# A change to a kernel

A Trainium2 kernel in raw Bass. Each change is traced through the code before it is run; then its result is given, and at the end why.

## The inputs

From the reference program:

~~~python
kernel_name = 'mk_gnn_resnorm_d1_gnn_r8_4d5555'
~~~

The reference program's inputs, by name, type and shape:

~~~text
x: float32 [12500, 128]
src: int32 [200000]
dst: int32 [200000]
edge_type_9: int32 [200000]
L0_gnn_W_msg: float32 [128, 128]
L0_gnn_b_msg: float32 [128]
L0_gnn_edge_embed: float32 [9, 128]
L0_gnn_W_ih: float32 [384, 128]
L0_gnn_W_hh: float32 [384, 128]
L0_gnn_b_ih: float32 [384]
L0_gnn_b_hh: float32 [384]
~~~

## The kernel

This version passes the check below. Parts that the changes do not touch are left out, as marked.

~~~python
import math
import concourse.bass as bass
from concourse import mybir
from contextlib import ExitStack
N, H, E, NT = 12500, 128, 200000, 9
P = 128
G = 4
TILES = 1564
ND = 3328
BN = 256
FB = 128
RUN = 16
NQ = ND // FB
CB0 = ND // BN
MOST = 4
HI = 98
HC = NT + HI
TAIL = N - (HI - 1) * P
SPREAD = math.sqrt(E * math.sqrt(ND / N) * (1 - math.sqrt(ND / N)))
T0 = int((E * math.sqrt(ND / N) - 4.5 * SPREAD) // (G * P)) * G
TC = int((E * math.sqrt(ND / N) + 4.5 * SPREAD) // P) + 2
NG = TILES - T0
GROUPS = NG // G
EP = TILES * P
W = 96
NB = 3
RING = 17
OB = 4
KB = 3 * OB
ROUNDS = TILES // RING
GP = 256
R = 4 * BN
NBLK = (N + BN - 1) // BN
ACC = N + 100
DUMP = N
TW = (G - 1) * NT + P + 1
EPS = 1e-5
MARGIN = 100.0
PARTS = 49
XU = 4
UNITS = -(-HI // XU)
PRE = UNITS + 2
LEAD = 4
REST = 4
AHEAD = 3
SWITCH = 22
FIRST = 4
STEPS = (3, 4)
SHIFT = 3
TURN_AT = (15, 18)
XS = 3 * HI * H // 2
BW = HC * FB // 2
# ... lines 53 to 58 left out
ALU = mybir.AluOpType
ACT = mybir.ActivationFunctionType
AX = mybir.AxisListType.X
ET = mybir.EngineType
def place(rank):
    return N * (rank / E) ** 2
def width(g):
    r = min(E, T0 * P + 512 * (g + 1))
    nodes = 512 * 2.0 * N * r / (E * E)
    return min(W, 4 * math.ceil((nodes + 7.0 * math.sqrt(512.0) * nodes / 512 + 4) / 4))
def tiles_for(n, m):
    mean = E * (math.sqrt((n + m) / N) - math.sqrt(n / N))
    return math.ceil((mean + 5.5 * math.sqrt(mean) + 1) / P)
def windows_of(run):
    out, n = [], run * RUN
    while n < (run + 1) * RUN:
        m = max([1] + [k for k in range(2, MOST + 1) if n % RUN + k <= RUN and tiles_for(n, k) == 1])
        out.append((n, m, tiles_for(n, m)))
        n += m
    return out
def even_blocks():
    work = {r: sum(t for _, _, t in windows_of(r)) for r in range(ND // RUN)}
    blocks = [[] for _ in range(NQ)]
    for r in sorted(work, key=lambda r: -work[r]):
        room = [b for b in blocks if len(b) < FB // RUN]
        min(room, key=lambda b: sum(work[k] for k in b)).append(r)
    blocks.sort(key=lambda b: sum(work[k] for k in b))
    return [r for b in blocks[:1] + blocks[:0:-1] for r in b]
RUNS = even_blocks()
NODES = [r * RUN + k for r in RUNS for k in range(RUN)]
PLACE = {n: i for i, n in enumerate(NODES)}
DS = [(n, m, k, tiles) for r in RUNS for n, m, tiles in windows_of(r) for k in range(tiles)]
SLOTS_N = len(DS)
J = -(-SLOTS_N // P)
PIECES = [(0, 4), (4, 8), (8, J)]
TURNS = [(a, min(a + 4, J)) for a in range(0, J, 4)]
BANKS = ND // MOST
def pieces(e):
    n, m, _, _ = DS[e]
    out, d = [], 0
    while d < m:
        b, held = divmod(PLACE[n] + d, MOST)
        w = min(m - d, MOST - held)
        out.append((b, held, d, w))
        d += w
    return out
BANK_LAST = {b: e for e in range(SLOTS_N) for b, _, _, _ in pieces(e)}
def slot_table():
    thr = [float(n) for n, _, _, _ in DS] + [0.0] * (J * P - SLOTS_N)
    off = [float(P * k) for _, _, k, _ in DS] + [0.0] * (J * P - SLOTS_N)
    end = [float(n + m) if k == t - 1 else -1.0 for n, m, k, t in DS] + [-1.0] * (J * P - SLOTS_N)
    keys = [n * HC for n in thr]
    return [[t[j * P + p] for t in (thr, off, end, keys) for j in range(J)] for p in range(P)]
STAGES = ("cn", "hh", "ms", "ih", "rz", "t2", "th", "yt", "turn", "bn", "sd", "ln")
SLOTS = (("cn",), ("hh", "ms"), ("ih", "rz"), ("t2", "th", "zero"), ("yt",), (), (), ("turn",), ("bn",), ("sd", "ln"))
def dense_units():
    units = []
    for q in range(NQ + 1):
        own = [("B", i) for i, d in enumerate(DS) if PLACE[d[0]] // FB == q]
        parts = [("F", q - 1, f) for f in range(PARTS)] if q else []
        dve = sum(0.33 + 0.026 * DS[u[1]][1] for u in own)
        pe = sum(0.03 + 0.045 * DS[u[1]][1] for u in own) + 0.35 * len(parts)
        mixed = sorted([((k + 0.5) / len(own), u) for k, u in enumerate(own)] +
                       [((k + 0.5) / PARTS, u) for k, u in enumerate(parts)])
        span = max(dve / 0.67, pe / 0.70)
        units += [(span / len(mixed), u) for _, u in mixed]
        if q:
            units.append((0.0, ("C", q - 1)))
    return units
def schedule():
    units = dense_units()
    total = sum(w for w, _ in units)
    items, lb, ub, low, clear = [], [], [], ND, ND + R
    first, main = list(range(CB0)), list(range(CB0, NBLK))
    done, spent, active, late, added = 0, 0.0, [], None, 0
    def pick(g, top):
        if first and added >= 2 * (first[0] + 1):
            return first.pop(0)
        if main and (g >= GROUPS or top - MARGIN >= BN * (main[0] + 1)):
            return main.pop(0)
        return None
    def step(g, top):
        nonlocal done, low, clear
        out = []
        for a in list(active):
            slot = a.pop(0)
            for it in slot:
                if it[0] == "zero":
                    clear = max(clear, BN * (it[2] + 1) + R)
            out += slot
            if not a:
                active.remove(a)
        if late is None:
            free = not active
        else:
            free = len(active) < 2 and (not active or len(SLOTS) - len(active[-1]) >= SHIFT - 1)
        b = pick(g, top) if free else None
        if b is not None:
            slots = [[(s, done, b) for s in slot if s != "zero" or b >= CB0] for slot in SLOTS]
            if b >= CB0:
                low = BN * (b + 1)
                if b + 1 < NBLK and (BN * (b + 1) - ND) % R == 0:
                    slots[5].append(("wrap", b + 1))
            done += 1
            active.append(slots)
        return out
    for g in range(GROUPS):
        ub.append(float(clear - W))
        top = place(min(E, T0 * P + 512 * (g + 1)))
        assert top + MARGIN < clear - W
        chunks = [[("G", g)]]
        if not units and late is None and not first:
            late = done
        n = STEPS[late is not None]
        outs = [step(g, place(T0 * P + 512 * g)) for _ in range(n)]
        lb.append(float(low))
        while units and g >= LEAD and spent <= total * (g - LEAD) / (GROUPS - REST - LEAD):
            w, u = units.pop(0)
            spent += w
            chunks.append([u])
            if u[0] == "C":
                added += 1
        chunks[min(1, len(chunks) - 1)].append(("GA", g))
        for c in range(n):
            chunks[max(min(1, len(chunks) - 1), (len(chunks) * c) // n)].extend(outs[c])
        for c in chunks:
            items += c
    assert not units
    items.append(("end",))
    if late is None:
        late = done
    while active or first or main:
        items += step(GROUPS, N)
    return items, lb, ub, late
ITEMS, LB, UB, LATE = schedule()
WG = [width(g) for g in range(GROUPS)]
ORDER = [it[2] for it in ITEMS if it[0] == "hh"]
POS = {b: i for i, b in enumerate(ORDER)}
STORES = [BN // RUN if b < CB0 else 1 for b in ORDER]
def stored(i):
    return 16 * sum(STORES[:i + 1])
def updates_before():
    n, start, out = 0, 0, {}
    for it in ITEMS:
        if it[0] in ("G", "end"):
            start = n
        if it[0] in ("cn", "hh"):
            out[(it[0], it[1])] = start
        out[it] = n
        if it[0] == "wrap":
            start = n + 2
        n += {"GA": 1, "zero": 1, "wrap": 2}.get(it[0], 0)
    return out
BEFORE = updates_before()
def wing(i, slow):
    return 0 if slow or i < LATE else (i - LATE + 1) % 2
def before(i, slow):
    j = i - 1
    while j >= 0 and wing(j, slow) != wing(i, slow):
        j -= 1
    return j + 1
def loaded(i, slow):
    return sum(wing(j, slow) == wing(i, slow) for j in range(i + 1))
def table_of(i, slow):
    return 0 if not slow and ORDER[i] < CB0 else 1 + wing(i, slow)
def counted(i, slow):
    return sum(table_of(j, slow) > 0 for j in range(i + 1))
def gnn_kernel(nc, x, xT, srcT, dstT, typT, dstG, dstC, dstS, dstB, rec, srcA, typA, dstE, low, table,
               wmT, bmsg, emb, wihT, whhT, bih, bhh, out):
    ctx = ExitStack()
    with ctx:
        def sb(name, shape, dt=F32):
            return ctx.enter_context(nc.sbuf_tensor(name, shape, dt))
        def pb(name, shape):
            return ctx.enter_context(nc.psum_tensor(name, shape, F32))
        def sem(name):
            return ctx.enter_context(nc.semaphore(name))
# ... lines 236 to 238 left out
        bw = [mem[:, XS + 2 * (R + W) + k * BW:XS + 2 * (R + W) + (k + 1) * BW] for k in range(2)]
        Bb = [b.bitcast(F16).rearrange("p (h d) -> p h d", h=HC) for b in bw]
        whole = mem[:, 0:2 * ACC].rearrange("p (a n) -> p a n", a=2)
        recI = bw[1][:, 0:J * 3 * P].bitcast(I32).rearrange("p (j e c) -> p j e c", j=J, c=3)
# ... lines 243 to 245 left out
        at = [0]
        def early(n):
            at[0] += n
            assert at[0] <= BW
            return bw[0][:, at[0] - n:at[0]]
        pre = bw[0][:, 0:2 * J * P].bitcast(F16).rearrange("p (c j e) -> p c j e", c=4, j=J)
        gI = early(2 * G * P).bitcast(I32).rearrange("p (j e) -> p j e", j=2)
        coarseI = early(TC).bitcast(I32)
        dstI = early(NG).bitcast(I32)
        early(max(0, 2 * J * P - at[0]))
        hiI = bw[0][:, at[0]:at[0] + J * P].bitcast(I32).rearrange("p (j e) -> p j e", j=J)
        typI = early(NG).bitcast(I32)
        sortI = early(TILES + 1).bitcast(I32)
        gm = early(2 * GP).rearrange("p (a g) -> p a g", a=2)
        idx = sb("idx", [P, NG], I32)
        rel = sb("rel", [P, GROUPS, G], F16)
        typ = sb("typ", [P, NG], F16)
        prm = sb("prm", [P, 2, J * P, 2], F16)
        lo, key = (prm[:, c, :, :] for c in range(2))
        dtyp = sb("dtyp", [P, J * P], F16)
        words = prm[:, :, :, :].rearrange("p c n t -> p (c n t)").bitcast(F32)
        fineI = words[:, 0:J * P].bitcast(I32).rearrange("p (j e) -> p j e", j=J)
        one = sb("one", [P, 1])
        gbI = sb("gbI", [1, GROUPS], I32)
        vi = sb("vi", [1, 8])
        flag = sb("flag", [1, 1], I32)
        iota = sb("iota", [P, MOST * HC], F16)
        ident = sb("ident", [P, P])
        nid = sb("nid", [P, P], BF16)
        pid = sb("pid", [P, P], BF16)
        xg = sb("xg", [P, RING, 3 * H], BF16)
        ohs = sb("ohs", [P, AHEAD, G * W])
        lbF = ohs[0:1, :, :].rearrange("p a w -> p (a w)")[:, 0:3 * GROUPS]
        tohb = sb("tohb", [P, AHEAD, TW], BF16)
        ohk = sb("ohk", [P, KB, MOST * HC], BF16)
        junk = ohk[:, :, :].rearrange("p k n -> p (k n)")
        chk = junk[0:1, 0:6 * GROUPS].bitcast(F32)
        ohl = sb("ohl", [P, KB, P], BF16)
        head = ohl[:, :, :].rearrange("p k n -> p (k n)").bitcast(F32)
        tab = head[:, 0:4 * J]
        thr, off, end, keys = (tab[:, k * J:(k + 1) * J] for k in range(4))
        cnt1, cnt2, blkI, recP = (head[:, k * J:(k + 1) * J] for k in range(4, 8))
        blkI, recP = blkI.bitcast(I32), recP.bitcast(I32)
        badc = head[:, 8 * J:9 * J + 2]
        bmb = head[0:NT, 2 * H:3 * H]
        sel = sb("sel", [P, NT - 1 + P], BF16)
        tohs = sb("tohs", [P, NT])
        spare = sb("spare", [P, 1])
        mm = sb("mm", [P, 2, 2])
        wm = sb("wm", [P, H])
        em = sb("em", [NT, H])
        emc = sb("emc", [P, 2, H], F32R)
        cnts = sb("cnts", [P, 3, BN], F32R)
        wih = sb("wih", [P, 3 * H])
        whh = sb("whh", [P, 3 * H])
        bi = sb("bi", [P, 3])
        bh = sb("bh", [P, 3])
        bs = sb("bs", [P, 2])
        eps = sb("eps", [P, 1])
        xb = sb("xb", [P, BN])
        xbs = [xb[:, :], mem[:, 5 * BN:6 * BN]]
        arena = sb("arena", [P, 8 * BN])
        x1 = arena[:, :].rearrange("p (c n) -> p c n", c=4)
        temps = [arena[:, 0:5 * BN], mem[:, 0:5 * BN]]
        rzs = [a[:, 0:2 * BN].rearrange("p (a n) -> p a n", a=2) for a in temps]
        tns = [a[:, 2 * BN:4 * BN].rearrange("p (a n) -> p a n", a=2) for a in temps]
        yTs = [a[:, 4 * BN:5 * BN] for a in temps]
        yo = arena[:, 5 * BN:6 * BN].rearrange("p (s h) -> p s h", s=2)
        den = arena[:, 6 * BN:7 * BN]
        st = sb("st", [P, 2, 6])
        mv = sb("mv", [P, 2, 2])
        rs = sb("rs", [P, 2])
        sd = sb("sd", [P, 2])
        x_d = nc.dram_tensor("x_split", (N, 3 * H), BF16, kind="Internal").ap()
        g_d = nc.dram_tensor("g_scratch", (2 * GP,), F32, kind="Internal").ap()
        psb = pb("psb", [P, NB, 512])
        psf = pb("psf", [P, 2, 512])
        psg = pb("psg", [P, 512])
        pA = pb("pA", [P, 512])
        pB = pb("pB", [P, 512])
        xbank = [pA[:, :], pB[:, :], psf[:, 0, :], psf[:, 1, :]]
        banks = [(pA[:, :], pB[:, :]), (psb[:, 0, :], psb[:, 1, :])]
        g2 = psg[:, 0:2 * W].rearrange("p (a w) -> p a w", a=2)
        g2s = psg[:, 0:2 * P].rearrange("p (a w) -> p a w", a=2)
        names = ("s_idx s_gl s_dt s_tl s_lb s_w s_io s_id s_d s_mg s_sg s_bg s_fl s_tab s_dc s_so "
                 "s_blk s_ptr s_z s_bad s_sum s_prm s_tm s_te s_cp s_si s_st "
                 "s_cn s_used s_oh s_grp s_acc s_ok s_kd s_eb s_fd s_toh s_tr s_sl s_main "
                 "s_pm s_ms s_hh s_pg s_rz s_t2 s_n s_y s_pt s_mv s_sd s_ln s_xc s_p1 s_xe s_p2 s_xl s_xw s_nid s_o").split()
        S = {n: sem(n) for n in names}
        s_g = [sem(f"s_g{i}") for i in range(RING)]
        s_xd = [sem(f"s_xd{i}") for i in range(4)]
        s_fine = [sem(f"s_fine{i}") for i in range(len(PIECES))]
        s_rec = [sem(f"s_rec{i}") for i in range(len(PIECES))]
        s_x = [sem(f"s_x{i}") for i in range(2)]
        def xg32(slot):
            return xg[:, slot, 0:2 * H].bitcast(F32)
        def onehots(g):
            w = WG[g]
            f = ohs[:, g % AHEAD, 0:G * w]
            halves = f.bitcast(BF16).rearrange("p (g w k) -> p g w k", g=G, k=2)
            return f.rearrange("p (g w) -> p g w", g=G), halves[:, :, :, 1]
        def unit(u):
            return u * XU, min((u + 1) * XU, HI)
        def size(b):
            n = min(BN, N - b * BN)
            return b * BN, n, n // 2
        def read_flag(engine):
            return nc.values_load(flag[0:1, 0:1], engines=[engine], min_val=0, max_val=100,
                                  skip_runtime_bounds_check_because="a count of violated conditions")
        def store(sp, i):
            n0, n, q = size(ORDER[i])
            sp.wait_ge(S["s_ln"], i + 1)
            if ORDER[i] < CB0:
                for k in range(BN // RUN):
                    n, p = NODES[n0 + k * RUN], k * RUN // 2
                    sp.dma_start(out[n:n + RUN, :].rearrange("(p s) h -> p (s h)", s=2),
                                 yo[p:p + RUN // 2, :, :].rearrange("p s h -> p (s h)")).then_inc(S["s_o"], 16)
            else:
                sp.dma_start(out[n0:n0 + n, :].rearrange("(p s) h -> p (s h)", s=2),
                             yo[0:q, :, :].rearrange("p s h -> p (s h)")).then_inc(S["s_o"], 16)
        block = ctx.enter_context(nc.Block())
        @block.sync
        def _(sp):
            sp.dma_start(coarseI, dstC.partition_broadcast(P)).then_inc(S["s_dc"], 16)
            def load_x(u):
                if u >= 4:
                    sp.wait_ge(S["s_p1"], u - 3)
                h0, h1 = unit(u)
                full = min(h1, HI - 1)
                sp.dma_start(x1[:, u % 4, 0:(full - h0) * H].rearrange("p (h f) -> p h f", f=H),
                             x[h0 * P:full * P, :].rearrange("(h p) f -> p h f", p=P)).then_inc(s_xd[u % 4], 16)
                if full < h1:
                    sp.dma_start(x1[0:TAIL, u % 4, (full - h0) * H:(h1 - h0) * H],
                                 x[full * P:N, :]).then_inc(s_xd[u % 4], 16)
# ... lines 380 to 392 left out
            def split_out(u):
                h0, h1 = unit(u)
                full = min(h1, HI - 1)
                sp.wait_ge(S["s_xl"], u + 1)
                sp.dma_start(x_d[h0 * P:full * P, :].rearrange("(h p) f -> p h f", p=P),
                             xs[:, h0:full, :, :].rearrange("p h c f -> p h (c f)")).then_inc(S["s_xw"], 16)
                if full < h1:
                    sp.dma_start(x_d[full * P:N, :],
                                 xs[0:TAIL, full, :, :].rearrange("p c f -> p (c f)")).then_inc(S["s_xw"], 16)
            def finish(slow):
                for i, b in enumerate(ORDER):
                    n0, n, q = size(b)
                    w = wing(i, slow)
                    if before(i, slow):
                        sp.wait_ge(S["s_y"], before(i, slow))
                    elif w:
                        sp.wait_ge(S["s_fd"], NQ)
                    sp.dma_start(xbs[w][:, 0:n], xT[:, n0:n0 + n]).then_inc(s_x[w], 16)
                    if i >= LATE + 2:
# ... lines 412 to 426 left out
        def _(pool):
# ... lines 428 to 434 left out
            pool.memset(tohb[:, :, :], 0.0).then_inc(S["s_z"], 1)
            pool.memset(emc[:, :, :].bitcast(F32), 0.0).then_inc(S["s_z"], 1)
            pool.memset(cnts[:, :, :].bitcast(F32), 0.0).then_inc(S["s_z"], 1)
            pool.memset(sel[:, :], 0.0).then_inc(S["s_z"], 1)
# ... lines 439 to 441 left out
            def gather(p, split, idx=idx):
                if p >= RING:
                    pool.wait_ge(S["s_used"], p - RING + 1)
                pool.indirect_dma_start(
                    out=xg[:, p % RING, :] if split else xg32(p % RING), out_offset=None, in_=x_d if split else x,
                    in_offset=bass.IndirectOffsetOnAxis(ap=idx[:, p:p + 1], axis=0),
                ).then_inc(s_g[p % RING], 16)
# ... lines 449 to 466 left out
            with pool.If(bad == 0):
                pool.wait_ge(S["s_xw"], 16 * (UNITS + 1))
                for p in range(SWITCH * G, NG):
                    gather(p, True)
            with pool.Else():
                pool.wait_ge(S["s_si"], 16)
                for p in range(SWITCH * G, TILES):
                    gather(p, False, slow_idx)
        @block.vector
        def _(v):
            cnt = [0]
            def link(ins):
                cnt[0] += 1
                ins.then_inc(S["s_d"], 1)
                v.wait_ge(S["s_d"], cnt[0])
            def more(ins):
                cnt[0] += 1
                ins.then_inc(S["s_d"], 1)
            def settle():
                v.wait_ge(S["s_d"], cnt[0])
            v.wait_ge(S["s_id"], 2)
            v.tensor_scalar(pid[:, :], ident[:, :], 1.0, None, ALU.mult)
            v.tensor_scalar(nid[:, :], ident[:, :], -1.0, None, ALU.mult).then_inc(S["s_nid"], 1)
            more(v.memset(one[:, :], 1.0))
            more(v.memset(eps[:, :], EPS))
# ... lines 492 to 495 left out
            for j0, j1 in PIECES:
                for j in range(j0, j1):
                    more(v.tensor_scalar(junk[:, 0:TC], coarseI, thr[:, j:j + 1], None, ALU.is_lt, ALU.add,
                                         accum_out=cnt1[:, j:j + 1]))
                    settle()
                link(v.tensor_scalar(cnt1[:, j0:j1], cnt1[:, j0:j1], 1.0, 0.0, ALU.subtract, ALU.max))
                v.tensor_copy(blkI[:, j0:j1], cnt1[:, j0:j1]).then_inc(S["s_blk"], 1)
            def pointers(k):
                j0, j1 = PIECES[k]
                v.wait_ge(s_fine[k], 16 * (j1 - j0))
                for j in range(j0, j1):
                    more(v.tensor_scalar(junk[:, 0:P], fineI[:, j, :], thr[:, j:j + 1], None, ALU.is_lt, ALU.add,
                                         accum_out=cnt2[:, j:j + 1]))
                    settle()
                c1, c2 = cnt1[:, j0:j1], cnt2[:, j0:j1]
                link(v.scalar_tensor_tensor(out=c2, in0=c1, scalar=float(P), in1=c2, op0=ALU.mult, op1=ALU.add))
                link(v.tensor_tensor(c2, c2, off[:, j0:j1], ALU.add))
                v.tensor_scalar(recP[:, j0:j1], c2, 3.0, None, ALU.mult).then_inc(S["s_ptr"], 1)
            def dense_keys(k):
                j0, j1 = PIECES[k]
                srcs, dsts, typs = (recI[:, j0:j1, :, c] for c in range(3))
                high = hiI[:, j0:j1, :]
                low7, key0, kind0, base = (pre[:, c, j0:j1, :] for c in range(4))
                more(v.tensor_scalar(high, srcs, 7, None, ALU.arith_shift_right))
                more(v.scalar_tensor_tensor(out=base, in0=dsts, scalar=float(HC),
                                            in1=keys[:, j0:j1].unsqueeze(2).to_broadcast([P, j1 - j0, P]),
                                            op0=ALU.mult, op1=ALU.subtract))
                more(v.tensor_scalar(kind0, typs, 0.0, float(NT - 1), ALU.max, ALU.min))
                settle()
                more(v.scalar_tensor_tensor(out=low7, in0=high, scalar=float(-P), in1=srcs, op0=ALU.mult, op1=ALU.add))
                more(v.tensor_scalar(base, base, float(HC * (MOST + 1)), float(NT), ALU.min, ALU.add))
                settle()
                more(v.tensor_tensor(key0, base, high, ALU.add))
# ... lines 529 to 531 left out
            v.tensor_reduce(mm[:, 0, :], gI, AX, ALU.min)
            v.tensor_reduce(mm[:, 1, :], gI, AX, ALU.max).then_inc(S["s_mg"], 1)
            pointers(1)
            v.wait_ge(S["s_tl"], 16)
            more(v.tensor_scalar(typ[:, :], typI, 0.0, float(NT - 1), ALU.max, ALU.min))
            v.wait_ge(S["s_so"], 16)
            more(v.scalar_tensor_tensor(out=junk[:, 0:TILES], in0=sortI[:, 0:TILES], scalar=0.0,
                                        in1=sortI[:, 1:TILES + 1], op0=ALU.add, op1=ALU.is_gt,
                                        accum_out=badc[:, J:J + 1]))
            more(v.scalar_tensor_tensor(out=badc[:, J + 1:J + 2], in0=sortI[:, TILES - 1:TILES], scalar=float(ND),
                                        in1=sortI[:, 0:1], op0=ALU.max, op1=ALU.is_le))
            more(v.tensor_scalar(vi[:, 1:2], coarseI[0:1, T0:T0 + 1], float(ND), None, ALU.is_ge))
            more(v.tensor_scalar(vi[:, 2:3], coarseI[0:1, TC - 1:TC], float(ND), None, ALU.is_lt))
            settle()
            pointers(2)
            v.wait_ge(S["s_dt"], 16)
            v.wait_ge(S["s_bg"], 16)
            link(v.tensor_scalar(gm[:, 0, 0:GROUPS], gm[:, 0, 0:GROUPS], float(ND), None, ALU.max))
            link(v.tensor_tensor(rel[:, :, :], dstI.rearrange("p (g t) -> p g t", t=G),
                                 gm[:, 0, 0:GROUPS].unsqueeze(2).to_broadcast([P, GROUPS, G]), ALU.subtract))
            v.wait_ge(s_rec[0], 16 * (PIECES[0][1] - PIECES[0][0]))
            dense_keys(0)
            v.wait_ge(S["s_lb"], 16)
            g0 = gm[0:1, 0, 0:GROUPS]
            def part(t, k, n):
                return t[:, k * GROUPS:k * GROUPS + n]
            more(v.tensor_tensor(part(chk, 0, GROUPS), gm[0:1, 1, 0:GROUPS], g0, ALU.subtract))
            more(v.tensor_tensor(part(chk, 1, GROUPS), part(lbF, 0, GROUPS), g0, ALU.is_gt))
            more(v.tensor_tensor(part(chk, 2, GROUPS), part(lbF, 1, GROUPS), g0, ALU.is_lt))
            settle()
            link(v.tensor_tensor(part(chk, 0, GROUPS), part(chk, 0, GROUPS), part(lbF, 2, GROUPS), ALU.is_ge))
            link(v.tensor_reduce(vi[:, 0:1], chk, AX, ALU.add))
            v.wait_ge(s_rec[1], 16 * (PIECES[1][1] - PIECES[1][0]))
            dense_keys(1)
            over = chk[:, 0:GROUPS]
            fold = 1 << ((N - ND) // R).bit_length() - 1
            while fold:
                link(v.tensor_scalar(over, g0, float(ND + fold * R), float(fold * R), ALU.is_ge, ALU.mult))
                link(v.tensor_tensor(g0, g0, over, ALU.subtract))
                fold //= 2
            more(v.tensor_scalar(gbI[:, :], g0, float(ND), None, ALU.subtract))
            v.wait_ge(S["s_w"], 16 * 7)
            more(v.tensor_tensor(em[:, :], em[:, :], bmb, ALU.add))
            v.wait_ge(S["s_z"], 6)
            link(v.tensor_tensor(bs[:, :], bi[:, 0:2], bh[:, 0:2], ALU.add))
            link(v.tensor_scalar(emc[0:NT, 0, :], em[:, :], 1.0, None, ALU.mult))
            link(v.tensor_tensor(emc[0:NT, 1, :], em[:, :], emc[0:NT, 0, :].bitcast(F32), ALU.subtract))
            link(v.tensor_scalar(bs[:, 1:2], bs[:, 1:2], -1.0, None, ALU.mult))
            v.wait_ge(s_rec[2], 16 * (PIECES[2][1] - PIECES[2][0]))
            v.tensor_tensor(badc[:, 0:J], recI[:, :, P - 1, 1], end, ALU.is_lt).then_inc(S["s_bad"], 1)
            v.wait_ge(S["s_sum"], 1)
            link(v.tensor_reduce(vi[:, 3:4], psg[0:1, 2 * P:2 * P + J + 2], AX, ALU.add))
            link(v.tensor_reduce(vi[:, 4:5], vi[:, 0:4], AX, ALU.add))
            v.tensor_scalar(flag[:, :], vi[:, 4:5], 100.0, None, ALU.min).then_inc(S["s_fl"], 1)
            dense_keys(2)
            v.wait_ge(S["s_io"], 1)
            v.wait_ge(S["s_z"], 6)
            v.wait_ge(S["s_fl"], 1)
            bad = read_flag(ET.DVE)
            def final(kind, i, b, slow, seen):
                n0, n, q = size(b)
                k = wing(i, slow)
                pA, pB = banks[k]
                r = rzs[k][:, :, 0:n]
                yT = yTs[k]
                o = (n0 - ND) % R
                t = tns[k][:, :, 0:n]
                xx = xbs[k][:, 0:n]
                c, p = table_of(i, slow), before(i, slow)
                if kind == "cn" and c:
                    if p:
                        v.wait_ge(S["s_pm"], p)
                    if slow and b < CB0:
                        for a in range(0, n, RUN):
                            v.tensor_copy(cnts[0:NT, c, a:a + RUN], whole[0:NT, 1, NODES[n0 + a]:NODES[n0 + a] + RUN])
                        v.drain().then_inc(S["s_cn"], 1)
                    else:
                        if not slow:
                            v.wait_ge(S["s_acc"], seen)
                        v.tensor_copy(cnts[0:NT, c, 0:n], whole[0:NT, 1, n0:n0 + n] if slow else ring[0:NT, 1, o:o + n]
                                      ).then_inc(S["s_cn"], 1)
                elif kind == "t2":
                    v.wait_ge(S["s_rz"], 2 * i + 2)
                    v.wait_ge(S["s_pg"], i + 1)
                    link(v.scalar_tensor_tensor(out=t[:, 0, :], in0=pB[:, 0:n], scalar=bh[:, 2:3],
                                                in1=r[:, 0, :], op0=ALU.add, op1=ALU.mult))
                    v.tensor_tensor(t[:, 1, :], t[:, 0, :], pB[:, BN:BN + n], ALU.add).then_inc(S["s_t2"], 1)
                elif kind == "yt":
                    v.wait_ge(S["s_n"], i + 1)
                    link(v.tensor_tensor(t[:, 0, :], xx, t[:, 1, :], ALU.subtract))
                    link(v.tensor_tensor(t[:, 0, :], t[:, 0, :], r[:, 1, :], ALU.mult))
                    v.wait_ge(S["s_pg"], i + 1)
                    v.scalar_tensor_tensor(out=yT[:, 0:n], in0=xx, scalar=2.0, in1=t[:, 0, :],
                                           op0=ALU.mult, op1=ALU.subtract).then_inc(S["s_y"], 1)
                elif kind == "bn":
                    v.wait_ge(S["s_pt"], i + 1)
# ... lines 628 to 633 left out
                elif kind == "ln":
                    v.wait_ge(S["s_sd"], i + 1)
                    if i:
                        v.wait_ge(S["s_o"], stored(i - 1))
                    link(v.reciprocal(rs[0:q, :], sd[0:q, :]))
                    for s in range(2):
                        ins = v.tensor_scalar(yo[0:q, s, :], pA[0:q, s * H:(s + 1) * H],
                                              mv[0:q, s, 0:1], rs[0:q, s:s + 1], ALU.subtract, ALU.mult)
                    ins.then_inc(S["s_ln"], 1)
                    v.wait_ge(S["s_ln"], i + 1)
# ... lines 644 to 647 left out
            linked = cnt[0]
            with v.If(bad == 0):
                settle()
                regs = {}
                def prepare(it):
# ... lines 653 to 663 left out
                    elif it[0] == "B":
                        a = it[1]
                        group = range(a, min(a + OB, SLOTS_N))
                        if a % (4 * P) == 0:
                            v.wait_ge(S["s_te"], 3 * (a // (4 * P) + 1))
                        if a >= KB:
                            v.wait_ge(S["s_kd"], a - KB + len(group))
                        k, m = len(group), max(DS[e][1] for e in group)
                        def pairs(oh, value, w):
                            w = -(-w // 2)
                            return v.tensor_tensor(
                                oh[:, a % KB:a % KB + k, 0:2 * w].rearrange("p k (c t) -> p k c t", t=2),
                                iota[:, 0:2 * w].rearrange("p (c t) -> p c t", t=2).unsqueeze(1)
                                .to_broadcast([P, k, w, 2]),
                                value[:, a:a + k, :].unsqueeze(2).to_broadcast([P, k, w, 2]), ALU.is_equal)
                        more(pairs(ohk, key, m * HC))
                        pairs(ohl, lo, P)
                        kinds = ohk[:, a % KB:a % KB + k, 0:m * HC].rearrange("p k (d c) -> p k d c", c=HC)
                        settle()
                        v.tensor_tensor(kinds[:, :, :, 0:NT],
# ... lines 684 to 686 left out
                def load_bases(table, at, k, hi):
                    _, vals = nc.values_load_multi_w_load_instructions(
                        table[0:1, at:at + k], engines=[ET.DVE], min_val=0, max_val=hi,
                        skip_runtime_bounds_check_because="the least destination of a group is a node")
                    return vals
# ... lines 692 to 724 left out
            with v.Else():
                cnt[0] = linked
                settle()
                for done in ("s_p1", "s_p2", "s_xe", "s_xl"):
                    v.wait_ge(S[done], UNITS)
                v.wait_ge(S["s_prm"], len(PIECES))
                v.wait_ge(S["s_te"], 3 * len(TURNS))
                link(v.memset(mem[:, 0:2 * ACC], 0.0))
                v.wait_ge(S["s_st"], 16)
# ... lines 734 to 756 left out
        def _(pe):
            def split(t):
                if t < UNITS:
                    h0, h1 = unit(t)
                    m = (h1 - h0) * H
                    pe.wait_ge(s_xd[t % 4], 16 * (t // 4 + 1) + (16 if h1 == HI else 0))
                    if t >= 4:
                        pe.wait_ge(S["s_xl"], t - 3)
# ... lines 765 to 777 left out
            def turn(a):
                j0, j1 = TURNS[a]
                pe.wait_ge(S["s_prm"], min(a, len(PIECES) - 1) + 1)
                for c in range(3):
                    i = 3 * a + c
                    if i >= NB:
                        pe.wait_ge(S["s_te"], i - NB + 1)
                    for j in range(j0, j1):
                        ins = pe.matmul(psb[:, i % NB, (j - j0) * P:(j - j0 + 1) * P], pre[:, c, j, :], pid[:, :],
                                        start=True, stop=True, skip_group_check=True)
                    ins.then_inc(S["s_tm"], 1)
# ... lines 789 to 799 left out
            def final(kind, i, b, slow, seen):
# ... lines 801 to 806 left out
                if kind == "hh":
# ... lines 808 to 821 left out
                    if w and p == 0:
                        pe.wait_ge(S["s_eb"], BANKS)
                    pe.wait_ge(s_x[w], 16 * loaded(i, slow))
                    pe.matmul(pB[:, 0:n], whh[:, 2 * H:3 * H], xx, start=True, stop=True, skip_group_check=True)
# ... lines 826 to 853 left out
            with pe.If(bad == 0):
                pe.wait_ge(S["s_id"], 2)
                for it in ITEMS:
# ... lines 857 to 879 left out
                    elif it[0] == "B":
                        e = it[1]
                        _, _, k, tiles = DS[e]
                        if e == 0:
                            pe.wait_ge(S["s_te"], 3 * len(TURNS))
                        if e % OB == 0:
                            pe.wait_ge(S["s_ok"], e // OB + 1)
                        for bank, held, d, m in pieces(e):
                            if bank >= NB and held == 0 and k == 0:
                                pe.wait_ge(S["s_eb"], bank - NB + 1)
                            ins = pe.matmul(psb[:, bank % NB, held * HC:(held + m) * HC], ohl[:, e % KB, :],
                                            ohk[:, e % KB, d * HC:(d + m) * HC], start=(k == 0), stop=(k == tiles - 1),
                                            skip_group_check=True)
                        ins.then_inc(S["s_kd"], 1)
                    elif it[0] == "F":
                        _, q, f = it
                        if f == 0:
                            pe.wait_ge(S["s_eb"], (q + 1) * FB // MOST)
                            if q == 0:
                                pe.wait_ge(S["s_xl"], UNITS)
                            elif q >= 2:
                                pe.wait_ge(S["s_cp"], q - 1)
                        for h in range(HI * f // PARTS, HI * (f + 1) // PARTS):
                            kk = P if h < HI - 1 else TAIL
                            for c in range(3):
                                ins = pe.matmul(psf[:, q % 2, 0:FB], xs[0:kk, h, c, :], Bb[q % 2][0:kk, NT + h, :],
                                                start=(h == 0 and c == 0), stop=(h == HI - 1 and c == 2),
                                                skip_group_check=True)
                        if f == PARTS - 1:
                            for t in range(NT):
                                ins = pe.matmul(psf[:, q % 2, FB:2 * FB], sel[:, NT - 1 - t:NT - 1 - t + P], Bb[q % 2][:, t, :], start=False,
                                                stop=(t == NT - 1), skip_group_check=True)
                            ins.then_inc(S["s_fd"], 1)
                    elif it[0] in STAGES:
                        final(*it, False, BEFORE[(it[0], it[1])] if it[0] in ("cn", "hh") else 0)
            with pe.Else():
                pe.wait_ge(S["s_id"], 2)
                pe.drain().then_inc(S["s_tr"], 1)
                with pe.Fori(0, ROUNDS) as i:
                    for s in range(RING):
                        t = i * RING + s
# ... lines 921 to 924 left out
                        pe.transpose(g2s[0:NT, 1, :], tohs[:, :], ident[:, :]).then_inc(S["s_tr"], 1)
                for i, b in enumerate(ORDER):
                    for s in STAGES:
                        final(s, i, b, True, 0)
        @block.scalar
        def _(act):
            act.dma_start(idx[:, :], srcT).then_inc(S["s_idx"], 16)
            act.dma_start(tab, table).then_inc(S["s_tab"], 16)
            act.dma_start(wm[:, :], wmT).then_inc(S["s_w"], 16)
            act.dma_start(em[:, :], emb).then_inc(S["s_w"], 16)
            act.dma_start(bmb, bmsg.partition_broadcast(NT)).then_inc(S["s_w"], 16)
            act.dma_start(wih[:, :], wihT).then_inc(S["s_w"], 16)
# ... lines 937 to 939 left out
            def split(t):
                if t < UNITS:
                    h0, h1 = unit(t)
                    act.wait_ge(s_xd[t % 4], 16 * (t // 4 + 1) + (16 if h1 == HI else 0))
                    act.copy(xs[:, h0:h1, 0, :], x1[:, t % 4, 0:(h1 - h0) * H].rearrange("p (h f) -> p h f", f=H)
                             ).then_inc(S["s_xc"], 1)
                for back, c, done, ready in ((1, 1, "s_xe", "s_p1"), (2, 2, "s_xl", "s_p2")):
                    if back <= t < UNITS + back:
                        h0, h1 = unit(t - back)
                        act.wait_ge(S[ready], t - back + 1)
                        act.copy(xs[:, h0:h1, c, :], xbank[(t - back) % 4][:, 0:(h1 - h0) * H]
                                 .rearrange("p (h f) -> p h f", f=H)).then_inc(S[done], 1)
            def turned(a):
                j0, j1 = TURNS[a]
                cols, n = slice(j0 * P, j1 * P), (j1 - j0) * P
                for c in range(3):
                    i = 3 * a + c
                    act.wait_ge(S["s_tm"], i + 1)
                    if c < 2:
                        act.copy(prm[:, c, cols, :], psb[:, i % NB, 0:n].unsqueeze(2).to_broadcast([P, n, 2])
                                 ).then_inc(S["s_te"], 1)
                    else:
                        act.copy(dtyp[:, cols], psb[:, i % NB, 0:n]).then_inc(S["s_te"], 1)
            for t in range(PRE):
                split(t)
# ... lines 965 to 967 left out
                if t == 10:
                    act.wait_ge(S["s_sg"], 16)
                    act.dma_start(gm.rearrange("p a g -> p (a g)"), g_d.partition_broadcast(P)).then_inc(S["s_bg"], 16)
                if t in TURN_AT:
                    turned(TURN_AT.index(t))
            for a in range(len(TURN_AT), len(TURNS)):
                turned(a)
            act.wait_ge(S["s_fl"], 1)
            bad = read_flag(ET.Activation)
            def final(kind, i, b, slow):
                n0, n, q = size(b)
                w = wing(i, slow)
                p = before(i, slow)
                pA, pB = banks[w]
                rz, tn, msg = rzs[w], tns[w], yTs[w]
                if kind == "ms":
                    act.wait_ge(S["s_pm"], i + 1)
                    if p:
                        act.wait_ge(S["s_pt"], p)
                    if w and p == 0:
                        act.wait_ge(S["s_fd"], NQ)
                    act.copy(msg[:, 0:n], pB[:, BN:BN + n]).then_inc(S["s_ms"], 1)
                elif kind == "rz":
                    act.wait_ge(S["s_pg"], i + 1)
                    if p:
                        act.wait_ge(S["s_y"], p)
                    for k in range(2):
                        act.activation(rz[:, k, 0:n], pA[:, k * BN:k * BN + n], ACT.Sigmoid,
                                       bias=bs[:, k:k + 1], scale=1.0 if k == 0 else -1.0).then_inc(S["s_rz"], 1)
                elif kind == "th":
                    act.wait_ge(S["s_t2"], i + 1)
                    act.activation(tn[:, 1, 0:n], tn[:, 1, 0:n], ACT.Tanh, bias=bi[:, 2:3]).then_inc(S["s_n"], 1)
                elif kind == "sd":
                    act.wait_ge(S["s_mv"], i + 1)
                    if i:
                        act.wait_ge(S["s_ln"], i)
                    act.activation(sd[0:q, :], mv[0:q, :, 1], ACT.Sqrt, bias=eps[0:q, 0:1]).then_inc(S["s_sd"], 1)
            with act.If(bad == 0):
                for it in ITEMS:
                    if it[0] == "B":
                        e = it[1]
                        for bank, _, _, _ in pieces(e):
                            if BANK_LAST[bank] != e:
                                continue
                            q, n = bank * MOST // FB, bank * MOST % FB
                            act.wait_ge(S["s_kd"], e + 1)
                            if q >= 2 and n == 0:
                                act.wait_ge(S["s_fd"], q - 1)
                            act.copy(Bb[q % 2][:, :, n:n + MOST],
                                     psb[:, bank % NB, 0:MOST * HC].rearrange("p (d h) -> p h d", h=HC)
                                     ).then_inc(S["s_eb"], 1)
                    elif it[0] == "C":
                        q = it[1]
                        o = q % 2 * FB
                        act.wait_ge(S["s_fd"], q + 1)
                        if q >= 2:
                            act.wait_ge(S["s_pm"], POS[q // 2 - 1] + 1)
                        act.copy(cnts[0:NT, 0, o:o + FB], psf[0:NT, q % 2, FB:2 * FB])
                        act.copy(den[:, o:o + FB], psf[:, q % 2, 0:FB]).then_inc(S["s_cp"], 1)
                    elif it[0] in STAGES:
                        final(*it, False)
            with act.Else():
                act.dma_start(slow_idx, srcA).then_inc(S["s_si"], 16)
                act.dma_start(slow_tI, typA).then_inc(S["s_st"], 16)
                for i, b in enumerate(ORDER):
                    for s in STAGES:
                        final(s, i, b, True)
def kernel(x, src, dst, edge_type_9, L0_gnn_W_msg, L0_gnn_b_msg, L0_gnn_edge_embed, L0_gnn_W_ih,
           L0_gnn_W_hh, L0_gnn_b_ih, L0_gnn_b_hh):
    import numpy as np
    import concourse.bacc as bacc
    from concourse.bass_utils import run_bass_kernel_spmd
    cut = T0 * P
    def lay(a):
        return np.ascontiguousarray(a)
    def turned(a, fill):
        a = np.asarray(a)
        return np.concatenate([a[cut:], np.full(EP - E, fill, a.dtype), a[:cut]])
    def by_tile(a, fill):
        return lay(turned(a, fill).reshape(TILES, P).T)
    def repeated(a, n):
        return np.concatenate([a, np.repeat(a[-1:], n - a.shape[0])])
    x, src, dst, typ = np.asarray(x), np.asarray(src), np.asarray(dst), np.asarray(edge_type_9)
    sparse = slice(0, NG * P)
    padded = repeated(dst, EP + 1)
    records = np.stack([repeated(src, EP), repeated(dst, EP), repeated(typ, EP)], axis=1)
    def rows(a, fill, part):
        return lay(turned(a, fill)[part].reshape(-1, P).T)
    arrays = {
        "x": lay(x),
# ... lines 1058 to 1080 left out
    args = [nc.dram_tensor(f"in_{k}", a.shape, mybir.dt.from_np(a.dtype), kind="ExternalInput").ap()
            for k, a in arrays.items()]
    out = nc.dram_tensor("out_0", (N, H), F32, kind="ExternalOutput").ap()
# ... lines 1084 to 1087 left out
~~~

## The check

Each version is built for the chip and then run in the instruction-level simulator with its race detector on. The run must end, and the outputs must be finite and agree with the reference within bounds. A version can fail by a data race, a semaphore race, a deadlock, NaN or inf, wrong values, a read of memory that it has not written, or a refusal by the build. The simulator fills memory that was never written with NaN and refuses most reads of bytes that still belong to an earlier tile.

## Change 1, to the kernel above

~~~diff
--- before.py
+++ after.py
@@ -294,6 +294,8 @@
         mm = sb("mm", [P, 2, 2])
         wm = sb("wm", [P, H])
         em = sb("em", [NT, H])
+        with nc.sbuf_tensor("emraw", [P, 2, H], F32) as emraw:
+            pass
         emc = sb("emc", [P, 2, H], F32R)
         cnts = sb("cnts", [P, 3, BN], F32R)
         wih = sb("wih", [P, 3 * H])
@@ -574,7 +576,7 @@
             more(v.tensor_tensor(em[:, :], em[:, :], bmb, ALU.add))
             v.wait_ge(S["s_z"], 6)
             link(v.tensor_tensor(bs[:, :], bi[:, 0:2], bh[:, 0:2], ALU.add))
-            link(v.tensor_scalar(emc[0:NT, 0, :], em[:, :], 1.0, None, ALU.mult))
+            link(v.tensor_scalar(emraw[0:NT, 0, :], em[:, :], 1.0, None, ALU.mult))
             link(v.tensor_tensor(emc[0:NT, 1, :], em[:, :], emc[0:NT, 0, :].bitcast(F32), ALU.subtract))
             link(v.tensor_scalar(bs[:, 1:2], bs[:, 1:2], -1.0, None, ALU.mult))
             v.wait_ge(s_rec[2], 16 * (PIECES[2][1] - PIECES[2][0]))
~~~

### Trace

1. The hunks.
   - Hunk 1 allocates `emraw`, `[P, 2, H]` F32, in a `with` whose body is `pass`, between `em` and `emc`. The context closes at once.
   - Hunk 2 changes the output of one VectorE `tensor_scalar` from `emc[0:NT, 0, :]` (F32R) to `emraw[0:NT, 0, :]` (F32). No semaphore, loop, PSUM bank or tag changes.

2. Where does `emraw` lie? Its size is 2 * 128 * 4 = 1024 bytes per partition. `with nc.sbuf_tensor(...)` frees the tensor on exit. The next allocation, `emc = sb("emc", [P, 2, H], F32R)`, also takes 1024 bytes. With space taken again from the point just released, `emraw` and `emc` cover the same bytes. The final footprint does not grow, so no space sum is needed. A Python name remains after the `with`, so `emraw[0:NT, 0, :]` can still be formed.

3. Is the new operand legal? Input `em[:, :]` is `[NT, H]` in SBUF and the output is `[NT, H]`, partitions 0 to 8, F32 in SBUF. Shapes agree at 9 by 128, and a start at partition 0 suits VectorE. The instruction is legal as an instruction.

4. Who writes the bytes of `emc`?
   - GpSimd: `pool.memset(emc[:, :, :].bitcast(F32), 0.0).then_inc(S["s_z"], 1)` writes all 128 partitions under the name `emc`.
   - VectorE, after `v.wait_ge(S["s_z"], 6)`: the changed line now writes partitions 0 to 8, half 0, under the name `emraw`.
   - VectorE next: `link(v.tensor_tensor(emc[0:NT, 1, :], em[:, :], emc[0:NT, 0, :].bitcast(F32), ALU.subtract))` writes half 1 under `emc`.

   The printed lines show no other write of half 0.

5. Is there a race on these bytes? The memset precedes the copy through `s_z`. `link` increments `s_d` on the copy and waits for that count before the subtraction is issued, so the read after write on VectorE has the wait that the Trainium skill's VectorE page requires between two instructions. The `link` calls are unchanged in number, and `cnt[0]` advances as before. The final flag comes later in VectorE program order. No race and no hang arises.

6. Which values would result if bytes alone counted? The old copy wrote F32R, so half 0 held the value in that format and half 1 held the remainder `em - emc0`. The new copy writes unrounded F32. The subtraction reads those same bits through `.bitcast(F32)`, so half 1 becomes exactly 0. The two-part split then collapses: the matmuls on `emc` see unrounded data declared F32R and an empty correction. Those matmuls sit in the left-out part of `final`. Any loss would be only the rounding remainder of the embedding, a small relative error, so a large wrong value does not follow. A builder check that F32R matmul operands come from an F32R producer could object; the Trainium skill does not say what such a check examines.

7. Under which name are the bytes held at the first read? After step 4, the last writer of partitions 0 to 8, half 0, is `emraw`, a tensor allocated before `emc` and already released. The next instruction reads precisely 9 partitions by 512 bytes through `emc`. The check's statement is that the simulator refuses a read of bytes that still belong to an earlier tile. The earlier zero fill by GpSimd gave the bytes to `emc`, but the copy through `emraw` comes after it and hands them back to the older name. No write through `emc` stands between the copy and the subtraction, since they are adjacent lines. The read therefore meets bytes of another allocation on every schedule.

8. Would it differ if the two did not share an address? Then half 0 of `emc` would keep the memset's 0.0 and half 1 would become all of `em`, rounded to F32R. The sum would still carry the embedding approximately. That variant would not read unwritten bytes, but equal sizes and immediate release make the shared address the expected layout.

9. Other neighbours. `cnts`, `wih` and later tensors keep their places, since `emc` takes over the released range. The `bs` operations touch neither buffer. The later reads of `emc` half 0 by TensorE would meet the same ownership problem, but later than VectorE's subtraction.

10. Weighing. Ordering and shapes hold. The fault met first in the run is expected to be the subtraction's read of `emc[0:NT, 0, :]`, whose bytes were last written through the released `emraw`. Behind it ranks a build refusal over the unrounded F32R operand, then a pass with a slightly coarser embedding. The forecast is a refused read of another tile's data.

Verdict before the run: it reads memory that it has not written, or goes out of bounds (chance of passing: 21 in 100).

### Result

The version read memory that it had not written, or went out of bounds.

~~~text
RuntimeError: Attempt to read data for sbuf tensor emc (id: 32) accessed memory that's potentially conflicting with
  - emraw (line 297, 
~~~

## Trying a fix

Step 7 found this fault: the refused `emc` read is the subtraction's, of bytes last written through `emraw`, released before `emc` was allocated. The message, cut after "line 297", names line 297, where `emraw` is allocated. Sharing needs one owner, and step 6's lost rounding must return.

~~~diff
--- before.py
+++ after.py
@@ -295,7 +295,6 @@
         wm = sb("wm", [P, H])
         em = sb("em", [NT, H])
-        with nc.sbuf_tensor("emraw", [P, 2, H], F32) as emraw:
-            pass
         emc = sb("emc", [P, 2, H], F32R)
+        emraw = emc[:, :, :].bitcast(F32)
         cnts = sb("cnts", [P, 3, BN], F32R)
         wih = sb("wih", [P, 3 * H])
@@ -578,4 +577,5 @@
             link(v.tensor_tensor(bs[:, :], bi[:, 0:2], bh[:, 0:2], ALU.add))
             link(v.tensor_scalar(emraw[0:NT, 0, :], em[:, :], 1.0, None, ALU.mult))
+            link(v.tensor_scalar(emc[0:NT, 0, :], emraw[0:NT, 0, :], 1.0, None, ALU.mult))
             link(v.tensor_tensor(emc[0:NT, 1, :], em[:, :], emc[0:NT, 0, :].bitcast(F32), ALU.subtract))
             link(v.tensor_scalar(bs[:, 1:2], bs[:, 1:2], -1.0, None, ALU.mult))
~~~

`emraw` becomes an F32 view of `emc`, so the raw write and every later read belong to one live tensor. The added in-place copy rounds half 0 to F32R before the subtraction, and `link` orders each step while `cnt[0]` counts the extra increment. Space stays as in the passing kernel. The remaining risk is a build objection to an F32 writer of `emc`, though the GpSimd `memset` already writes it through the same bitcast. A pass is expected. Chance of passing: 94 in 100.

The patched version was refused by the build.

~~~text
DOES NOT COMPILE: [INTERNAL_ERROR] [NCC_INLA001] Unhandled exception with message: === BIR verification failed ===
Reason: Instruction output is consumed by FP32r matmult I-19617 but is not rounded to FP32r
Instruction: I-10183
Opcode: TensorScalarPtr
Instruction Source: (TensorScalarPtr: I-10183)Source Kernel "kernel:"File "kernel.py",line 578
Output index: 0
Argument AP:
Access Pattern: [[256,9],[1,128]]
Offset: 0
Memory Location: {emc}@SB<0,207552>(128x1024)#Internal DebugInfo: <emc||[128, 2, 128]>
[cut]
~~~

### A second try, on top of the first

The first try closed the ownership fault, since the build now objects instead of the simulator, but its patch fell short. The message names `TensorScalarPtr` I-10183 at line 578. Its output is `{emc}` at offset 0, pattern [[256,9],[1,128]]: 9 partitions of 128 elements with a row of 2 * 128, hence half 0. That is the copy into `emraw[0:NT, 0, :]`, an F32 view of `emc`. FP32r matmult I-19617 consumes `emc`, and the rounding copy one line later does not excuse the unrounded writer. The raw value needs storage outside `emc`, with only the rounding copy writing half 0. `bmb` is F32 and 9 by 128; its printed use ends with the addition into `em`, so it supplies that storage without more space. A second released allocation would bring back mixed owners.

~~~diff
--- before.py
+++ after.py
@@ -296,5 +296,5 @@
         em = sb("em", [NT, H])
         emc = sb("emc", [P, 2, H], F32R)
-        emraw = emc[:, :, :].bitcast(F32)
+        emraw = bmb.unsqueeze(1)
         cnts = sb("cnts", [P, 3, BN], F32R)
         wih = sb("wih", [P, 3 * H])
~~~

The F32 copy now lands in `bmb`, and `emc` half 0 gets its value from an F32R output, as the build requires. The `link` on `bs` waits for the whole `cnt[0]`, including the addition that reads `bmb`, so overwriting it is ordered. Both later copies are linked too. No space is added. The remaining risk is a left-out use of these bytes of `ohl`, likely absent because `bmb` held live data until here. A pass is expected. Chance of passing: 93 in 100.

The patched version passed the check.

The pass confirms the repair: the raw copy lies in `bmb`, and `emc` is written under its own name in F32R; a chip was not tried. It cures the fault, giving up the separate allocation and its sharing of bytes with `emc`. The raw copy is now only a detour: both halves of `emc` get the values that the unchanged kernel gave them. "Closed the ownership fault, since the build now objects instead of the simulator" is false: a build refusal precedes the simulator, so that run showed nothing there. That left-out lines spare `bmb` was a guess.

## Why change 1 failed

The deciding rule is the check's refusal to read bytes that still belong to an earlier tile. Before the change, producer and reader both named `emc`, so no second owner arose.

A second rule showed in the tries: the build refused an FP32r matmul operand because a `tensor_scalar` wrote it without rounding. It let the `memset` through an F32 view of `emc` pass. The output `emc[0:NT, 0, :]`, declared F32R, had met it. In the failing version the raw write went to another named tensor, which the build let through.

For the ownership fault only the checker objects. By the code, both names reach the same bytes and `link` orders the write before the read. Apart from that, the F32 write makes the second half `em - em`, exactly 0, so the two-part split is lost; what that does to the results on a chip was not measured.

The trace in hindsight. The forecast was right. Steps 2 and 7 decide the case, and both hold.

The result settles two doubts. Step 2 assumed that released space is taken again, and step 8 weighed the case without a shared address; the conflict between the two names confirms the sharing.

Step 6's possible F32R refusal did not stop the changed kernel, but it stopped the first try, where the unrounded write went to `emc` itself. That refusal also confirms that a matmul consumes `emc`, which steps 6 and 9 had to take from left-out lines. The patched version restores the split named in step 6: it rounds the raw copy into `emc` before the subtraction.

To carry over. When a change redirects a write to a tensor whose `with` has already closed, check which later allocation took its bytes and under which name they are next read. A correct semaphore wait does not satisfy the simulator's ownership check. Where the tensor feeds an F32R matmul, check also that each computed write to it is rounded to F32R: here the build refused such a write through an F32 view, even with a rounding copy behind it.
